# A change to a kernel

A Trainium2 kernel in Tile. Each change is traced through the code before it is run; then its result is given, and at the end why.

## The kernel

This version passes the check below. Parts that the changes do not touch are left out, as marked.

~~~python
from contextlib import ExitStack
import concourse.bass as bass
import concourse.tile as tile
from concourse import mybir
from concourse.masks import make_identity
from concourse._compat import with_exitstack
F32 = mybir.dt.float32
F32R = mybir.dt.float32r
I32 = mybir.dt.int32
AF = mybir.ActivationFunctionType
ALU = mybir.AluOpType
PSUM = bass.MemoryType.PSUM
P = 128
TB = 512
NJ = TB // P
D = 512
NK = D // P
DI = 1024
NX = DI // P
NS = 16
NH = 16
HD = 64
FF = 2048
NF = FF // P
LN_EPS = 1e-5
LOG_FLOOR = -1.0e4
EXP_MAX = 88.72283
@with_exitstack
def model_kernel(ctx: ExitStack, tc: tile.TileContext, t: dict, out: bass.AP):
    nc = tc.nc
    ctx.enter_context(nc.allow_non_contiguous_dma(reason="small parameter columns"))
    BATCH, SEQ, _ = t["L0_attn_hidden_states"].shape
    NBLK = BATCH * SEQ // TB
    BPS = SEQ // TB
    xin = t["L0_attn_hidden_states"].rearrange("b (k j p) d -> (b k) p j d", p=P, j=NJ)
# ... lines 36 to 56 stand in the diff
        return c
    def row(name, n, pool=cp, dma=nc.scalar):
        r = pool.tile([P, n], F32, tag=name, name=name)
        dma.dma_start(r, t[name].partition_broadcast(P))
        return r
# ... lines 62 to 118 stand in the diff
    nc.vector.tensor_scalar(rootA, alog, EXP_MAX, None, ALU.is_le)
    nc.vector.tensor_tensor(rootA, rootA, alog, ALU.mult)
    nc.scalar.activation(rootA, rootA, AF.Exp, scale=0.5)
    rootN = cp.tile([P, NH], F32, tag="rootN", name="rootN")
    nc.vector.tensor_scalar(rootN, rootA, -1.0, None, ALU.mult)
    def softplus(o, z, n):
        def tmp(k):
            return sp.tile([P, n], F32, tag=f"sp{k}", name=f"sp{k}", bufs=1)
        e, r, s, s2, p = (tmp(k) for k in range(5))
        nc.vector.scalar_tensor_tensor(e, z, -1.0, z, ALU.mult, ALU.min)
        nc.scalar.activation(e, e, AF.Exp)
        nc.vector.tensor_scalar(r, e, 2.0, None, ALU.add)
        nc.vector.reciprocal(r, r)
        nc.vector.tensor_tensor(s, e, r, ALU.mult)
        nc.vector.tensor_tensor(s2, s, s, ALU.mult)
        nc.vector.tensor_scalar(p, s2, 1.0 / 15.0, None, ALU.mult)
        for d in (13, 11, 9, 7, 5, 3):
            nc.vector.scalar_tensor_tensor(p, p, 1.0 / d, s2, ALU.add, ALU.mult)
        nc.vector.scalar_tensor_tensor(p, p, 1.0, s, ALU.add, ALU.mult)
        nc.vector.tensor_scalar(r, z, 0.0, None, ALU.max)
        nc.vector.scalar_tensor_tensor(o, p, 2.0, r, ALU.mult, ALU.add)
    def transposed(pool, b, bufs, tag="xT", split=False):
        kinds = [("h", F32R), ("l", F32R)] if split else [("", F32)]
        pieces = [
            pool.tile([P, NK, TB], dt, tag=tag + n, name=f"xT{n}{b}", bufs=bufs) for n, dt in kinds
        ]
        for k in range(NK):
            pt = bank("pt")
            for j in range(NJ):
                nc.tensor.transpose(
                    pt[:, j * P : (j + 1) * P], X[b][:, j, k * P : (k + 1) * P], ident
                )
            xT = pieces[0]
            if split:
                nc.scalar.copy(xT[:, k, :], pt)
                nc.vector.tensor_tensor(
                    pieces[1][:, k, :], pt, xT[:, k, :].bitcast(F32), ALU.subtract
                )
            elif k % 2:
                nc.scalar.copy(xT[:, k, :], pt)
            else:
                nc.vector.tensor_copy(xT[:, k, :], pt)
        return pieces if split else xT
    def layernorm(b):
        mv = sp.tile([P, NJ, 2], F32, tag="mv", name="mv")
        for j in range(NJ):
            st = sp.tile([P, 6], F32, tag="st", name="st", bufs=4)
            nc.vector.bn_stats(st, X[b][:, j, :])
            nc.vector.bn_aggr(mv[:, j, :], st)
        rs = sp.tile([P, NJ, 1], F32, tag="rs", name="rs")
        nc.scalar.activation(rs, mv[:, :, 1:2], AF.Sqrt, bias=eps)
        nc.vector.reciprocal(rs, rs)
        for j in range(NJ):
            nc.vector.tensor_scalar(
                X[b][:, j, :], X[b][:, j, :], mv[:, j, 0:1], rs[:, j, :],
                ALU.subtract, ALU.mult,
            )
    def causal_conv(acc, xpad, w):
        for k in range(3):
# ... lines 178 to 409 stand in the diff
    cw1 = c1.tile([P, NK, 4], F32, tag="cw1", name="cw1")
    for k in range(4):
        nc.sync.dma_start(cw1[:, :, k], t["L1_attn_conv_w"][k].rearrange("(m p) -> p m", p=P))
    cb1 = column("L1_attn_conv_b", NK, c1, nc.sync)
    apar = column("L1_attn_a_param", NK, c1, nc.sync)
    big = column("L1_attn_b_ig", NK, c1, nc.sync)
    bag = column("L1_attn_b_ag", NK, c1, nc.sync)
    bout = row("L1_attn_b_out", D, c1, nc.sync)
    gs = column("L1_ffn_gate_scale", NF, c1, nc.sync)
    us = column("L1_ffn_up_scale", NF, c1, nc.sync)
    dsc = row("L1_ffn_down_scale", D, c1, nc.sync)
    spos = c1.tile([P, NK], F32, tag="spos", name="spos")
    softplus(spos, apar, NK)
    nc.vector.tensor_scalar(spos, spos, 8.0, None, ALU.mult)
    sneg = c1.tile([P, NK], F32, tag="sneg", name="sneg")
    nc.vector.tensor_scalar(sneg, spos, -1.0, None, ALU.mult)
    GW = 512
    NG = FF // GW
    GK = GW // P
    odd = c1.tile([P, NK + 3 * NG * NK], F32, tag="odd", name="odd")
    def later_layers(exact):
        suffix = "" if exact else "g"
        WT = F32R if exact else F32
        w1 = wp.tile([P, 5, NK, D], F32, tag="wA", name="w1" + suffix)
        for i, name in enumerate(("w_x", "w_y", "w_ig", "w_ag", "w_out")):
            nc.sync.dma_start(w1[:, i], t[f"L1_attn_{name}"].rearrange("(k p) o -> p k o", p=P))
        early = ExitStack()
        ep = early.enter_context(tc.tile_pool(name="early" + suffix, bufs=1))
# ... lines 438 to 442 left out
        def load_integers(w, which, g):
            for half in range(2):
                st = ep.tile([P, 2, GW], I32, tag="st", name="st" + suffix, bufs=2)
                nc.sync.dma_start(st, sources[which][g, :, 2 * half : 2 * half + 2, :])
                for q in range(2):
                    k = 2 * half + q
                    nc.gpsimd.tensor_scalar(w[:, k, :], st[:, q, :], 1.0, -128.0, ALU.mult, ALU.add)
                    if exact:
                        junk = ep.tile([P, GW], mybir.dt.bfloat16, tag="junk", name="junkw")
                        i = NK + ("wg", "wu", "wd").index(which) * NG * NK + g * NK + k
                        nc.vector.scalar_tensor_tensor(
                            junk, st[:, q, :], -128.0, w[:, k, :].bitcast(F32),
                            ALU.add, ALU.not_equal, accum_out=odd[:, i : i + 1],
                        )
        def weights(pool, which, g):
            w = pool.tile([P, NK, GW], WT, tag=f"{which}{g}", name=f"{which}{g}{suffix}")
            load_integers(w, which, g)
            return w
        with tc.tile_pool(name="lin" + suffix, bufs=2) as lp:
            if exact:
                wf = lp.tile([P, NK, D], F32R, tag="wfr", name="wfr", bufs=1)
                for k in range(NK):
                    nc.vector.tensor_copy(wf[:, k, :], w_f0[:, k, :])
                    junk = lp.tile([P, D], mybir.dt.bfloat16, tag="junkf", name="junkf")
                    nc.vector.scalar_tensor_tensor(
                        junk, w_f0[:, k, :], 1.0, wf[:, k, :].bitcast(F32),
                        ALU.mult, ALU.not_equal, accum_out=odd[:, k : k + 1],
                    )
            else:
                wf = lp.tile([P, NK, D], F32, tag="wfr", name="wfg", bufs=1)
                nc.sync.dma_start(wf, t["L0_ffn_weight"].rearrange("(k p) o -> p k o", p=P))
            for b in range(NBLK):
                if not exact:
                    nc.sync.dma_start(X[b], x_mid[b])
                xT = transposed(lp, b, 2, split=exact)
                xT = xT if exact else [xT]
                o = lp.tile([P, NJ, D], F32, tag="o", name="o")
                ssq = sp.tile([P, NJ], F32, tag="ssq", name="ssq")
                for j in range(NJ):
                    po = bank("po")
                    for k in range(NK):
                        for q, x in enumerate(xT):
                            nc.tensor.matmul(
                                po, x[:, k, j * P : (j + 1) * P], wf[:, k, :],
                                start=(k == 0 and q == 0), stop=(k == NK - 1 and x is xT[-1]),
                            )
                    nc.vector.tensor_tensor(o[:, j, :], po, f0s, ALU.mult)
                    junk = lp.tile([P, D], F32, tag="junk", name="junk")
                    nc.scalar.activation(junk, o[:, j, :], AF.Square, accum_out=ssq[:, j : j + 1])
                norm = sp.tile([P, NJ], F32, tag="norm", name="norm")
                nc.scalar.activation(norm, ssq, AF.Sqrt)
                v = sp.tile([P, NJ], F32, tag="v", name="v")
                nc.vector.tensor_scalar(v, norm, 1e-7, None, ALU.max)
                f = sp.tile([P, NJ], F32, tag="f", name="f")
                nc.scalar.activation(f, v, AF.Tanh)
                nc.vector.tensor_scalar(v, v, 1e-7, None, ALU.add)
                nc.vector.reciprocal(v, v)
# ... lines 500 to 502 left out
                nc.vector.reciprocal(norm, norm)
                nc.vector.tensor_scalar(norm, norm, 0.99, 1.0, ALU.mult, ALU.min)
                nc.vector.tensor_tensor(f, f, norm, ALU.mult)
                for j in range(NJ):
                    nc.vector.scalar_tensor_tensor(
                        X[b][:, j, :], o[:, j, :], f[:, j : j + 1], X[b][:, j, :],
                        ALU.mult, ALU.add,
                    )
                layernorm(b)
        wg, wu, wd = ([weights(ep, which, 0)] for which in ("wg", "wu", "wd"))
        with tc.tile_pool(name="rec" + suffix, bufs=1) as rp:
            carry = rp.tile([P, NK, 3], F32, tag="carry", name="carry1")
            last = rp.tile([P, NK], F32, tag="last", name="last")
            def product(i, m, rhs):
                pm = bank("p1")
                for k in range(NK):
                    nc.tensor.matmul(
                        pm, w1[:, i, k, m * P : (m + 1) * P], rhs[:, k, :],
                        start=(k == 0), stop=(k == NK - 1),
                    )
                return pm
            def branches(b):
                xT = transposed(rp, b, 1)
                cv = rp.tile([P, NK, TB], F32, tag="cv", name="cv", bufs=2)
                y = rp.tile([P, NK, TB], F32, tag="y", name="y", bufs=2)
                for m in range(NK):
                    pm = product(0, m, xT)
                    xpad = rp.tile([P, 3 + TB], F32, tag="xpad", name="xpad1", bufs=2)
                    if b % BPS == 0:
                        nc.gpsimd.memset(xpad[:, 0:3], 0.0)
                    else:
                        nc.gpsimd.tensor_copy(xpad[:, 0:3], carry[:, m, :])
                    nc.scalar.activation(xpad[:, 3:], pm, AF.Identity, bias=bx[:, m : m + 1])
                    if b % BPS < BPS - 1:
                        nc.gpsimd.tensor_copy(carry[:, m, :], xpad[:, TB : TB + 3])
                    nc.vector.tensor_scalar(
                        cv[:, m, :], xpad[:, 3:], cw1[:, m, 3:4], cb1[:, m : m + 1],
                        ALU.mult, ALU.add,
                    )
                    causal_conv(cv[:, m, :], xpad, cw1[:, m, :])
                for m in range(NK):
                    pm = product(1, m, xT)
                    nc.scalar.activation(y[:, m, :], pm, AF.Gelu, bias=by[:, m : m + 1])
                return cv, y
            def recurrence(b, cv, y):
                first = b % BPS == 0
                gx = rp.tile([P, NK, TB], F32, tag="gx", name="gx")
                ga = rp.tile([P, NK, TB], F32, tag="ga", name="ga")
                al = rp.tile([P, NK, TB], F32, tag="al", name="al")
                for m in range(NK):
                    pm = product(2, m, cv)
                    nc.scalar.activation(gx[:, m, :], pm, AF.Sigmoid, bias=big[:, m : m + 1])
                    nc.gpsimd.tensor_tensor(gx[:, m, :], gx[:, m, :], cv[:, m, :], ALU.mult)
                for m in range(NK):
                    pm = product(3, m, cv)
                    nc.scalar.activation(ga[:, m, :], pm, AF.Sigmoid, bias=bag[:, m : m + 1])
                for m in range(NK):
                    nc.scalar.activation(al[:, m, :], ga[:, m, :], AF.Exp, scale=sneg[:, m : m + 1])
                    nc.scalar.activation(
                        ga[:, m, :], ga[:, m, :], AF.Tanh, scale=spos[:, m : m + 1]
                    )
                    a2 = rp.tile([P, TB], F32, tag="t2", name="a2", bufs=4)
                    nc.gpsimd.tensor_tensor(a2, al[:, m, :], al[:, m, :], ALU.mult)
                    nc.vector.scalar_tensor_tensor(
                        ga[:, m, :], a2, 1.0, ga[:, m, :], ALU.add, ALU.mult
                    )
                for m in range(NK):
                    nc.scalar.activation(ga[:, m, :], ga[:, m, :], AF.Sqrt)
                    if first:
# ... lines 572 to 574 left out
                    hs = rp.tile([P, TB], F32, tag="t2", name="hs", bufs=4)
                    nc.vector.tensor_tensor_scan(
                        hs, al[:, m, :], gx[:, m, :], 0.0 if first else last[:, m : m + 1],
                        ALU.mult, ALU.add,
                    )
                    if b % BPS < BPS - 1:
                        nc.vector.tensor_copy(last[:, m : m + 1], hs[:, TB - 1 : TB])
                    nc.vector.tensor_tensor(y[:, m, :], y[:, m, :], hs, ALU.mult)
            def project(b, y):
                for j in range(NJ):
                    po = bank("po")
                    for k in range(NK):
                        nc.tensor.matmul(
                            po, y[:, k, j * P : (j + 1) * P], w1[:, 4, k, :],
                            start=(k == 0), stop=(k == NK - 1),
                        )
                    r = rp.tile([P, D], F32, tag="t2", name="r1", bufs=4)
                    nc.vector.tensor_tensor(r, po, bout, ALU.add)
                    nc.gpsimd.tensor_tensor(X[b][:, j, :], X[b][:, j, :], r, ALU.add)
                layernorm(b)
            ahead = branches(0)
            for b in range(NBLK):
                cv, y = ahead
                recurrence(b, cv, y)
                if b + 1 < NBLK:
                    ahead = branches(b + 1)
                project(b, y)
        with tc.tile_pool(name="ffn" + suffix, bufs=1) as fp:
            wA = wp.tile([P, 5 * NK * D], WT, tag="wA", name="wd_xT" + suffix)
            NX4 = NK * TB
            for g in range(1, NG):
                wg.append(weights(fp, "wg", g))
                wu.append(weights(fp, "wu", g))
                w = wA[:, (g - 1) * NX4 : g * NX4].rearrange("p (k c) -> p k c", c=GW)
                load_integers(w, "wd", g)
                wd.append(w)
            pieces = [
                wA[:, i * NX4 : (i + 1) * NX4].rearrange("p (k c) -> p k c", c=TB)
                for i in ((3, 4) if exact else (3,))
            ]
            def by_channel(b):
                for k in range(NK):
                    pt = bank("pt")
                    for j in range(NJ):
                        nc.tensor.transpose(
                            pt[:, j * P : (j + 1) * P], X[b][:, j, k * P : (k + 1) * P], ident
                        )
                    nc.scalar.copy(pieces[0][:, k, :], pt)
                    if exact:
                        nc.vector.tensor_tensor(
                            pieces[1][:, k, :], pt, pieces[0][:, k, :].bitcast(F32), ALU.subtract
                        )
            def hidden(m):
                g, cols = m // GK, slice(m % GK * P, m % GK * P + P)
                pgu = []
                for w in (wg, wu):
                    pm = bank("pgu")
# ... lines 632 to 647 left out
                hh = fp.tile([P, TB], F32R, tag="hh", name="hh", bufs=3)
# ... lines 649 to 661 left out
            for b in range(NBLK):
                po = [bank(f"po{j}") for j in range(NJ)]
# ... lines 664 to 677 left out
                if exact and b == 1:
                    count = sp.tile([P, 1], F32, tag="count", name="count")
                    nc.vector.reduce_sum(count, odd, axis=mybir.AxisListType.X)
                    pc = bank("pc")
# ... lines 682 to 720 left out
~~~

## The check

Each version is built for the chip and then run in the instruction-level simulator with its race detector on. The run must end, and the outputs must be finite and agree with the reference within bounds. A version can fail by a data race, a semaphore race, a deadlock, NaN or inf, wrong values, a read of memory that it has not written, or a refusal by the build. The simulator fills memory that was never written with NaN and refuses most reads of bytes that still belong to an earlier tile. Tile gives a tile its slot at its first write; tiles of one tag take their slots in the order in which the code first writes them, while other ready work may be reordered; a deadlock over slots is found when the kernel is built.

## Change 1, to the kernel above

~~~diff
--- before.py
+++ after.py
@@ -36,21 +36,22 @@
     xout = out.rearrange("b (k j p) d -> (b k) p j d", p=P, j=NJ)
     x_mid = tc.dram_tile([NBLK, P, NJ, D], F32, name="x_mid")
     cp = ctx.enter_context(tc.tile_pool(name="const", bufs=1))
-    xp = ctx.enter_context(tc.tile_pool(name="x", bufs=1))
-    wp = ctx.enter_context(tc.tile_pool(name="w", bufs=1))
     sp = ctx.enter_context(tc.tile_pool(name="small", bufs=2))
     ps = ctx.enter_context(tc.tile_pool(name="ps", bufs=8, space=PSUM))
     def bank(name):
         return ps.tile([P, 512], F32, tag="mm", name=name)
-    X = [xp.tile([P, NJ, D], F32, tag=f"x{i}", name=f"x{i}") for i in range(NBLK)]
-    nc.sync.dma_start(X[0], xin[0])
+    first_layer = ExitStack()
+    mp = first_layer.enter_context(tc.tile_pool(name="mamba", bufs=1))
     IN_DIM = t["L0_attn_W_in"].shape[1]
-    w_in = wp.tile([P, NK, IN_DIM], F32, tag="wA", name="w_in")
+    w_in = mp.tile([P, NK, IN_DIM], F32, tag="w_in", name="w_in")
+    L = mp.tile([P, NH, TB], F32, tag="L", name="L")
+    def tokens():
+        return mp.tile([P, NJ, D], F32, tag="x", name="x", bufs=3)
+    X = [tokens() for _ in range(3)]
     w_in_src = t["L0_attn_W_in"].rearrange("(k p) c -> p k c", p=P)
-    for lo, hi in ((2 * DI, IN_DIM), (DI, 2 * DI), (0, DI)):
-        nc.sync.dma_start(w_in[:, :, lo:hi], w_in_src[:, :, lo:hi])
-    for i in range(1, NBLK):
-        nc.sync.dma_start(X[i], xin[i])
+    for j in range(0, NJ, 2):
+        nc.sync.dma_start(X[0][:, j : j + 2], xin[0][:, j : j + 2])
+    nc.scalar.dma_start(w_in[:, :, 2 * DI : IN_DIM], w_in_src[:, :, 2 * DI : IN_DIM])
     def column(name, n, pool=cp, dma=nc.scalar):
         c = pool.tile([P, n], F32, tag=name, name=name)
         dma.dma_start(c, t[name].rearrange("(m p) -> p m", p=P))
@@ -62,57 +63,52 @@
     dtb = row("L0_attn_dt_bias", NH)
     alog = row("L0_attn_A_log", NH)
     cw_src, cb_src = t["L0_attn_conv_w"], t["L0_attn_conv_b"]
+    NBC = 2 * NS
+    cwr = cp.tile([NBC, 4], F32, tag="cwr", name="cwr")
+    nc.scalar.dma_start(cwr, cw_src[DI : DI + NBC])
+    cbr = cp.tile([NBC, 1], F32, tag="cbr", name="cbr")
+    nc.scalar.dma_start(cbr, cb_src[DI : DI + NBC].rearrange("(p o) -> p o", o=1))
     cwx = cp.tile([P, NX, 4], F32, tag="cwx", name="cwx")
     nc.scalar.dma_start(cwx, cw_src[0:DI].rearrange("(m p) k -> p m k", p=P))
     cbx = cp.tile([P, NX], F32, tag="cbx", name="cbx")
     nc.scalar.dma_start(cbx, cb_src[0:DI].rearrange("(m p) -> p m", p=P))
-    cwB = cp.tile([NS, 4], F32, tag="cwB", name="cwB")
-    nc.scalar.dma_start(cwB, cw_src[DI : DI + NS])
-    cbB = cp.tile([NS, 1], F32, tag="cbB", name="cbB")
-    nc.scalar.dma_start(cbB, cb_src[DI : DI + NS].rearrange("(p o) -> p o", o=1))
-    cwC = cp.tile([P, 4], F32, tag="cwC", name="cwC")
-    cbC = cp.tile([P, 1], F32, tag="cbC", name="cbC")
-    for r in range(P // NS):
-        nc.scalar.dma_start(cwC[r * NS : (r + 1) * NS, :], cw_src[DI + NS : DI + 2 * NS])
-        nc.scalar.dma_start(
-            cbC[r * NS : (r + 1) * NS, :],
-            cb_src[DI + NS : DI + 2 * NS].rearrange("(p o) -> p o", o=1),
-        )
+    for lo in range(DI, 2 * DI, D):
+        nc.sync.dma_start(w_in[:, :, lo : lo + D], w_in_src[:, :, lo : lo + D])
     dskip = cp.tile([P, NX], F32, tag="dskip", name="dskip")
     for hh in range(2):
-        nc.scalar.dma_start(
+        nc.sync.dma_start(
             dskip[hh * HD : (hh + 1) * HD, :],
             t["L0_attn_D_skip"].rearrange("(m two) -> two m", two=2)[hh].partition_broadcast(HD),
         )
-    normw = column("L0_attn_norm_w", NX)
+    normw = column("L0_attn_norm_w", NX, dma=nc.sync)
+    nc.sync.dma_start(X[1], xin[1])
+    nc.sync.dma_start(w_in[:, :, 0:DI], w_in_src[:, :, 0:DI])
+    w_out = mp.tile([P, NX, D], F32, tag="w_out", name="w_out")
+    nc.sync.dma_start(w_out, t["L0_attn_W_out"].rearrange("(m p) o -> p m o", p=P))
+    nc.sync.dma_start(X[2], xin[2])
     ident = cp.tile([P, P], F32, tag="ident", name="ident")
     make_identity(nc, ident)
     ones = cp.tile([P, 1], F32, tag="ones", name="ones")
     nc.gpsimd.memset(ones, 1.0)
     eps = cp.tile([P, 1], F32, tag="eps", name="eps")
     nc.gpsimd.memset(eps, LN_EPS)
-    le = cp.tile([P, P], F32, tag="le", name="le")
-    nc.gpsimd.memset(le, 1.0)
-    nc.gpsimd.affine_select(
-        out=le, in_=le, compare_op=ALU.is_ge, fill=0.0, base=0,
-        pattern=[[1, P]], channel_multiplier=-1,
+    id4 = cp.tile([P, NJ, P], mybir.dt.bfloat16, tag="id4", name="id4")
+    nc.vector.tensor_copy(id4, ident.unsqueeze(1).to_broadcast([P, NJ, P]))
+    NR = 48
+    pick = cp.tile([NR, NH], F32R, tag="pick", name="pick")
+    nc.vector.tensor_tensor(pick, ident[:NR, 0:NH], ident[:NR, 32 : 32 + NH], ALU.add)
+    pickn = cp.tile([NR, NH, NS], F32R, tag="pickn", name="pickn")
+    nc.vector.tensor_copy(
+        pickn, pick.bitcast(F32).unsqueeze(2).to_broadcast([NR, NH, NS])
     )
-    gt = cp.tile([P, P], F32, tag="gt", name="gt")
-    nc.gpsimd.memset(gt, 1.0)
-    nc.gpsimd.affine_select(
-        out=gt, in_=gt, compare_op=ALU.is_gt, fill=0.0, base=0,
-        pattern=[[-1, P]], channel_multiplier=1,
+    pickc = cp.tile([NBC, 8, NS], F32, tag="pickc", name="pickc")
+    nc.vector.tensor_copy(pickc, ident[:NBC, NS:NBC].unsqueeze(1).to_broadcast([NBC, 8, NS]))
+    same = cp.tile([P, 2, HD], F32, tag="same", name="same")
+    nc.vector.tensor_reduce(
+        same[:, :, 0:1], ident.rearrange("p (r hh n) -> p hh r n", r=4, hh=2),
+        axis=mybir.AxisListType.XY, op=ALU.add,
     )
-    blk = cp.tile([P, 8, HD], F32, tag="blk", name="blk")
-    nc.gpsimd.memset(blk, 1.0)
-    nc.gpsimd.affine_select(
-        out=blk, in_=blk, compare_op=ALU.is_ge, fill=0.0, base=0,
-        pattern=[[-NS, 8], [0, HD]], channel_multiplier=1,
-    )
-    nc.gpsimd.affine_select(
-        out=blk, in_=blk, compare_op=ALU.is_ge, fill=0.0, base=NS - 1,
-        pattern=[[NS, 8], [0, HD]], channel_multiplier=-1,
-    )
+    nc.vector.tensor_copy(same[:, :, 1:HD], same[:, :, 0:1].to_broadcast([P, 2, HD - 1]))
     endless = cp.tile([P, NH], F32, tag="endless", name="endless")
     nc.vector.tensor_scalar(endless, alog, EXP_MAX, LOG_FLOOR, ALU.is_gt, ALU.mult)
     rootA = cp.tile([P, NH], F32, tag="rootA", name="rootA")
@@ -178,232 +174,252 @@
             nc.vector.scalar_tensor_tensor(
                 acc, xpad[:, k : k + TB], w[:, k : k + 1], acc, ALU.mult, ALU.add
             )
-    w_f0 = wp.tile([P, NK, D], F32, tag="wF", name="w_f0")
-    with tc.tile_pool(name="mamba", bufs=1) as mp:
-        w_out = mp.tile([P, NX, D], F32, tag="w_out", name="w_out")
-        nc.sync.dma_start(w_out, t["L0_attn_W_out"].rearrange("(m p) o -> p m o", p=P))
-        nc.sync.dma_start(w_f0, t["L0_ffn_weight"].rearrange("(k p) o -> p k o", p=P))
+    for m in range(NX):
+        nc.gpsimd.tensor_scalar(
+            w_out[:, m, :], w_out[:, m, :], normw[:, m : m + 1], 1.0, ALU.mult, ALU.mult
+        )
+    carry = mp.tile([P, NX + 1, 3], F32, tag="carry", name="carry")
+    a2 = mp.tile([P, NJ, NR], F32, tag="a2", name="a2")
+    nc.vector.memset(a2, 0.0)
+    zeros = mp.tile([P, P], F32, tag="zeros", name="zeros")
+    nc.vector.memset(zeros, 0.0)
+    def tmp(name):
+        return mp.tile([P, TB], F32, tag="tmp", name=name, bufs=6)
+    def convolved(pm, n, b, row, w, bias, dst, xpad):
+        if b % BPS == 0:
+            nc.gpsimd.memset(xpad[:n, 0:3], 0.0)
+        else:
+            nc.gpsimd.tensor_copy(xpad[:n, 0:3], carry[:n, row, :])
+        acc = tmp("acc")
+        nc.scalar.activation(acc[:n, :], pm[:n, :], AF.Identity, bias=bias, scale=w[:, 3:4])
+        if b % BPS < BPS - 1:
+            nc.gpsimd.tensor_copy(carry[:n, row, :], xpad[:n, TB : TB + 3])
+        causal_conv(acc[:n, :], xpad[:n, :], w)
+        nc.scalar.activation(dst, acc[:n, :], AF.Silu)
+    def in_proj(xT, lo, n, name):
+        pm = bank(name)
+        for k in range(NK):
+            nc.tensor.matmul(
+                pm[:n, :], w_in[:, k, lo : lo + n], xT[:, k, :],
+                start=(k == 0), stop=(k == NK - 1),
+            )
+        return pm
+    def pieces(x):
+        r = mp.tile([NR, TB], F32R, tag="rows", name="rows", bufs=2)
+        nc.vector.tensor_copy(r, x)
+        nc.vector.tensor_tensor(r[32:NR], x[32:NR], r[32:NR].bitcast(F32), ALU.subtract)
+        return r
+    def project(b):
+        if b >= 3:
+            X.append(tokens())
+            nc.sync.dma_start(X[b], xin[b])
+        xT = transposed(mp, b, 2)
+        pm = in_proj(xT, 2 * DI, NR, "pbc")
+        rows = mp.tile([P, 3 + TB], F32, tag="xpad", name="rpad", bufs=2)
+        nc.scalar.copy(rows[:NR, 3:], pm[:NR, :])
+        pdt = bank("pdt")
+        for j in range(NJ):
+            nc.tensor.transpose(
+                pdt[:, j * NH : (j + 1) * NH], rows[32:NR, 3 + j * P : 3 + (j + 1) * P],
+                ident[32:NR, 32:NR],
+            )
+        z = sp.tile([P, NJ, NH], F32, tag="z", name="z")
+        nc.vector.tensor_tensor(
+            z, pdt[:, : NJ * NH].rearrange("p (j h) -> p j h", h=NH),
+            dtb.unsqueeze(1).to_broadcast([P, NJ, NH]), ALU.add,
+        )
+        dt = sp.tile([P, NJ, NH], F32, tag="dt", name="dt")
+        softplus(
+            dt.rearrange("p j h -> p (j h)"), z.rearrange("p j h -> p (j h)"), NJ * NH
+        )
+        a = sp.tile([P, NJ, NH], F32, tag="a", name="a")
+        nc.vector.tensor_tensor(a, dt, rootA.unsqueeze(1).to_broadcast([P, NJ, NH]), ALU.mult)
+        nc.vector.scalar_tensor_tensor(
+            a, a, 1.0e18, rootN.unsqueeze(1).to_broadcast([P, NJ, NH]), ALU.min, ALU.mult
+        )
+        nc.vector.tensor_tensor(a, a, endless.unsqueeze(1).to_broadcast([P, NJ, NH]), ALU.min)
+        for lo in (0, 32):
+            nc.vector.tensor_scalar(a2[:, :, lo : lo + NH], a, LOG_FLOOR, None, ALU.max)
+        pa = bank("pa")
+        for j in range(NJ):
+            nc.tensor.transpose(pa[:NR, j * P : (j + 1) * P], a2[:, j, :], ident)
+        dA, cum = tmp("dA")[:NR], tmp("cum")[:NR]
+        nc.scalar.activation(dA, pa[:NR, :], AF.Exp)
+        for j in range(NJ):
+            w = slice(j * P, (j + 1) * P)
+            nc.vector.tensor_tensor_scan(
+                cum[:, w], dA[:, w], zeros[:NR], 1.0, ALU.mult, ALU.add
+            )
+        nc.vector.memset(dA.rearrange("r (j t) -> r j t", t=P)[:, :, 0:1], 0.0)
+        r = pieces(dA)
+        rc = pieces(cum)
+        BC = tmp("BC")[:NBC]
+        convolved(pm, NBC, b, NX, cwr, cbr, BC, rows)
+        pc = bank("pc")
+        nc.tensor.matmul(
+            pc, pickc.rearrange("r h n -> r (h n)"), BC, start=True, stop=True
+        )
+        CT = mp.tile([P, TB], F32, tag="CT", name="CT")
+        nc.scalar.copy(CT, pc)
+        pgm = bank("pgm")
+        pbt = bank("pbt")
+        for j in range(NJ):
+            s = slice(j * P, (j + 1) * P)
+            nc.tensor.matmul(pgm[:, s], BC[:NS, s], CT[:NS, s], start=True, stop=True)
+            nc.tensor.transpose(pbt[:, j * NS : (j + 1) * NS], BC[:NS, s], ident[:NS, :NS])
+        gm = mp.tile([P, TB], F32, tag="gm", name="gm")
+        nc.scalar.copy(gm, pgm)
+        bt = sp.tile([P, NJ, NS], F32, tag="bt", name="bt", bufs=1)
+        nc.vector.tensor_copy(bt, pbt[:, : NJ * NS].rearrange("p (j n) -> p j n", n=NS))
+        cdec = mp.tile([P, 2, TB], F32, tag="cdec", name="cdec")
+        over = sp.tile([P, 2, NJ], F32, tag="over", name="over")
+        for q in range(2):
+            pe = bank("pe")
+            nc.tensor.matmul(
+                pe, pickn[:, 8 * q : 8 * q + 8, :].rearrange("r h n -> r (h n)"), rc,
+                start=True, stop=True,
+            )
+            nc.vector.tensor_tensor(cdec[:, q, :], pe, CT, ALU.mult)
+            nc.vector.tensor_copy(
+                over[:, q, :].unsqueeze(2),
+                pe.rearrange("p (j t) -> p j t", t=P)[:, :, P - 1 : P],
+            )
+        xc = mp.tile([P, NX, TB], F32, tag="xc", name="xc", bufs=2)
+        bdec = mp.tile([P, NJ, NH, NS], F32, tag="bdec", name="bdec")
         for m in range(NX):
-            nc.gpsimd.tensor_scalar(
-                w_out[:, m, :], w_out[:, m, :], normw[:, m : m + 1], 1.0, ALU.mult, ALU.mult
-            )
-        w_c = mp.tile([P, NK, 8, NS], F32, tag="w_c", name="w_c")
-        for k in range(NK):
-            nc.vector.tensor_copy(
-                w_c[:, k],
-                w_in[:, k, 2 * DI + NS : 2 * DI + 2 * NS].unsqueeze(1).to_broadcast([P, 8, NS]),
-            )
-        carry = mp.tile([P, NX + 2, 3], F32, tag="carry", name="carry")
-        H = None
-        for b in range(NBLK):
-            first = b % BPS == 0
-            xT = transposed(mp, b, 1)
-            pdt = bank("pdt")
-            for j in range(NJ):
-                for k in range(NK):
-                    nc.tensor.matmul(
-                        pdt[:, j * NH : (j + 1) * NH],
-                        xT[:, k, j * P : (j + 1) * P],
-                        w_in[:, k, 2 * DI + 2 * NS : IN_DIM],
-                        start=(k == 0),
-                        stop=(k == NK - 1),
-                    )
-            z = sp.tile([P, NJ, NH], F32, tag="z", name="z")
-            nc.vector.tensor_tensor(
-                z, pdt[:, : NJ * NH].rearrange("p (j h) -> p j h", h=NH),
-                dtb.unsqueeze(1).to_broadcast([P, NJ, NH]), ALU.add,
-            )
-            dt = sp.tile([P, NJ, NH], F32, tag="dt", name="dt")
-            softplus(
-                dt.rearrange("p j h -> p (j h)"), z.rearrange("p j h -> p (j h)"), NJ * NH
-            )
-            a = sp.tile([P, NJ, NH], F32, tag="a", name="a")
-            nc.vector.tensor_tensor(a, dt, rootA.unsqueeze(1).to_broadcast([P, NJ, NH]), ALU.mult)
+            pm = in_proj(xT, DI + m * P, P, "px")
+            xpad = mp.tile([P, 3 + TB], F32, tag="xpad", name="xpad", bufs=2)
+            nc.scalar.copy(xpad[:, 3:], pm)
+            convolved(pm, P, b, m, cwx[:, m, :], cbx[:, m : m + 1], xc[:, m, :], xpad)
+            for h in (2 * m, 2 * m + 1):
+                pl = bank("pl")
+                nc.tensor.matmul(
+                    pl, pick[:, h : h + 1].to_broadcast([NR, P]), r, start=True, stop=True
+                )
+                nc.vector.tensor_tensor_scan(
+                    L[:, h, :], pl, id4.rearrange("p j t -> p (j t)"), 0.0, ALU.mult, ALU.add
+                )
+            if m % 2:
+                w = slice(2 * m - 2, 2 * m + 2)
+                ends = L[:, w, :].rearrange("p h (j t) -> p j h t", t=P)[:, :, :, P - 1 : P]
+                nc.vector.tensor_tensor(
+                    bdec[:, :, w, :], ends.to_broadcast([P, NJ, 4, NS]),
+                    bt.unsqueeze(2).to_broadcast([P, NJ, 4, NS]), ALU.mult,
+                )
+                for h in range(2 * m - 2, 2 * m + 2):
+                    nc.gpsimd.tensor_tensor(L[:, h, :], L[:, h, :], gm, ALU.mult)
+        return xT, dt, cdec, over, bdec, xc
+    def recur(b, H, dt, cdec, over, bdec, xc):
+        for c in range(NJ):
+            s = slice(c * P, (c + 1) * P)
+            first = b % BPS == 0 and c == 0
+            dtx = []
+            for q in range(2):
+                dtx.append(mp.tile([P, 8, HD], F32, tag="dtx", name="dtx", bufs=3))
+                w = slice(4 * q, 4 * q + 4)
+                pt = bank("pxt")
+                for i in range(4):
+                    nc.tensor.transpose(pt[:, i * P : (i + 1) * P], xc[:, 4 * q + i, s], ident)
+                nc.vector.tensor_tensor(
+                    dtx[q], pt.rearrange("p (h d) -> p h d", d=HD),
+                    dt[:, c, 8 * q : 8 * q + 8].unsqueeze(2).to_broadcast([P, 8, HD]), ALU.mult,
+                )
+                nc.gpsimd.tensor_tensor(
+                    xc[:, w, s], xc[:, w, s], dskip[:, w].unsqueeze(2).to_broadcast([P, 4, P]),
+                    ALU.mult,
+                )
+            for q in range(2):
+                w = slice(4 * q, 4 * q + 4)
+                py = bank("py").rearrange("p (i t) -> p i t", t=P)
+                if not first:
+                    for i in range(4):
+                        r = slice(32 * i, 32 * i + 32)
+                        nc.tensor.matmul(
+                            py[:, i, :], H[r, q, :], cdec[r, q, s], start=(i == 0), stop=False,
+                            skip_group_check=True,
+                        )
+                for i in range(4):
+                    for hh in range(2):
+                        h = 8 * q + 2 * i + hh
+                        nc.tensor.matmul(
+                            py[hh * HD : (hh + 1) * HD, i, :], dtx[q][:, 2 * i + hh, :], L[:, h, s],
+                            start=(first and i == 0), stop=(i == 3), skip_group_check=True,
+                        )
+                nc.vector.tensor_tensor(xc[:, w, s], xc[:, w, s], py, ALU.add)
+            if b % BPS < BPS - 1 or c < NJ - 1:
+                pst = bank("pst")
+                for q in range(2):
+                    for i in range(4):
+                        h = 8 * q + 2 * i
+                        nc.tensor.matmul(
+                            pst[32 * i : 32 * i + 32, q * P : (q + 1) * P],
+                            bdec[:, c, h : h + 2, :].rearrange("p h n -> p (h n)"),
+                            dtx[q][:, 2 * i : 2 * i + 2, :].rearrange("p h d -> p (h d)"),
+                            start=True, stop=True, tile_position=(0, 32 * i),
+                        )
+                Hn = mp.tile([P, 2, P], F32, tag="H", name="H", bufs=2)
+                nc.vector.tensor_tensor(
+                    Hn, pst[:, : 2 * P].rearrange("p (q d) -> p q d", q=2),
+                    same.rearrange("p h d -> p (h d)").unsqueeze(1).to_broadcast([P, 2, P]),
+                    ALU.mult,
+                )
+                if not first:
+                    for q in range(2):
+                        nc.vector.scalar_tensor_tensor(
+                            Hn[:, q, :], H[:, q, :], over[:, q, c : c + 1], Hn[:, q, :],
+                            ALU.mult, ALU.add,
+                        )
+                H = Hn
+        return H
+    def conclude(b, xT, xc):
+        sums = mp.tile([P, TB], F32, tag="sums", name="sums")
+        for m in range(NX):
+            pm = in_proj(xT, m * P, P, "pg")
+            g = tmp("g")
+            nc.scalar.activation(g, pm, AF.Silu)
+            nc.vector.tensor_tensor(xc[:, m, :], xc[:, m, :], g, ALU.mult)
+            sq = sums if m == 0 else tmp("sq")
+            nc.scalar.activation(sq, xc[:, m, :], AF.Square)
+            if m:
+                nc.gpsimd.tensor_tensor(sums, sums, sq, ALU.add)
+        pss = bank("pss")
+        for j in range(NJ):
+            nc.tensor.matmul(
+                pss[:, j : j + 1], sums[:, j * P : (j + 1) * P], ones, start=True, stop=True
+            )
+        rms = sp.tile([P, NJ], F32, tag="rms", name="rms")
+        nc.scalar.activation(rms, pss[:, :NJ], AF.Sqrt, bias=eps, scale=1.0 / DI)
+        nc.vector.reciprocal(rms, rms)
+        for j in range(NJ):
+            po = bank("po")
+            for m in range(NX):
+                nc.tensor.matmul(
+                    po, xc[:, m, j * P : (j + 1) * P], w_out[:, m, :],
+                    start=(m == 0), stop=(m == NX - 1),
+                )
             nc.vector.scalar_tensor_tensor(
-                a, a, 1.0e18, rootN.unsqueeze(1).to_broadcast([P, NJ, NH]), ALU.min, ALU.mult
-            )
-            nc.vector.tensor_tensor(a, a, endless.unsqueeze(1).to_broadcast([P, NJ, NH]), ALU.min)
-            nc.vector.tensor_scalar(a, a, LOG_FLOOR, None, ALU.max)
-            arep = sp.tile([P, NJ * NH, NS], F32, tag="arep", name="arep", bufs=1)
-            nc.vector.tensor_copy(
-                arep,
-                a.rearrange("p j h -> p (j h)").unsqueeze(2).to_broadcast([P, NJ * NH, NS]),
-            )
-            BT = mp.tile([NS, TB], F32, tag="BT", name="BT")
-            CT = mp.tile([P, TB], F32, tag="CT", name="CT")
-            xc = mp.tile([P, NX, TB], F32, tag="xc", name="xc")
-            g = mp.tile([P, NX, TB], F32, tag="g", name="g")
-            def in_proj(weights, n, name):
-                pm = bank(name)
-                for k in range(NK):
-                    nc.tensor.matmul(
-                        pm[:n, :], weights(k), xT[:, k, :], start=(k == 0), stop=(k == NK - 1)
-                    )
-                return pm
-            for m in range(-2, NX):
-                if m == -2:
-                    n, w, bias, dst = NS, cwB, cbB, BT
-                    weights = lambda k: w_in[:, k, 2 * DI : 2 * DI + NS]
-                elif m == -1:
-                    n, w, bias, dst = P, cwC, cbC, CT
-                    weights = lambda k: w_c[:, k].rearrange("p h n -> p (h n)")
-                else:
-                    n, w, bias, dst = P, cwx[:, m, :], cbx[:, m : m + 1], xc[:, m, :]
-                    weights = lambda k: w_in[:, k, DI + m * P : DI + (m + 1) * P]
-                pm = in_proj(weights, n, "px")
-                xpad = mp.tile([P, 3 + TB], F32, tag="xpad", name="xpad", bufs=2)
-                if first:
-                    nc.gpsimd.memset(xpad[:n, 0:3], 0.0)
-                else:
-                    nc.gpsimd.tensor_copy(xpad[:n, 0:3], carry[:n, m + 2, :])
-                nc.scalar.copy(xpad[:n, 3:], pm[:n, :])
-                acc = mp.tile([P, TB], F32, tag="acc", name="acc", bufs=2)
-                nc.scalar.activation(
-                    acc[:n, :], pm[:n, :], AF.Identity, bias=bias, scale=w[:, 3:4]
-                )
-                if b % BPS < BPS - 1:
-                    nc.gpsimd.tensor_copy(carry[:n, m + 2, :], xpad[:n, TB : TB + 3])
-                causal_conv(acc[:n, :], xpad[:n, :], w)
-                nc.scalar.activation(dst, acc[:n, :], AF.Silu)
-            for m in range(NX):
-                pm = in_proj(lambda k: w_in[:, k, m * P : (m + 1) * P], P, "pg")
-                nc.scalar.activation(g[:, m, :], pm, AF.Silu)
-            ssq = sp.tile([P, NJ], F32, tag="ssq", name="ssq")
-            if first:
-                H = mp.tile([P, 2, 8 * HD], F32, tag="H", name="H", bufs=2)
-                nc.gpsimd.memset(H, 0.0)
-            def decays(c):
-                s = slice(c * P, (c + 1) * P)
-                pe = bank("pe")
-                for u in range(2):
-                    nc.tensor.matmul(
-                        pe[:, u * P : (u + 1) * P],
-                        arep[:, c * NH + u * 8 : c * NH + u * 8 + 8, :].rearrange("p h n -> p (h n)"),
-                        le, start=True, stop=True,
-                    )
-                nc.tensor.matmul(pe[:, 2 * P : 2 * P + NH], gt, a[:, c, :], start=True, stop=True)
-                ec = mp.tile([P, 2 * P + NH], F32, tag="ec", name="ec", bufs=2)
-                nc.scalar.activation(ec, pe[:, : 2 * P + NH], AF.Exp)
-                cdec = mp.tile([P, 2, P], F32, tag="cdec", name="cdec", bufs=2)
-                nc.vector.tensor_tensor(
-                    cdec, ec[:, : 2 * P].rearrange("p (u i) -> p u i", u=2),
-                    CT[:, s].unsqueeze(1).to_broadcast([P, 2, P]), ALU.mult,
-                )
-                pg = bank("pgm")
-                nc.tensor.matmul(pg[:, :P], BT[:, s], CT[:NS, s], start=True, stop=True)
-                nc.tensor.transpose(pg[:, P : P + NS], BT[:, s], ident[:NS, :NS])
-                gm = mp.tile([P, P], F32, tag="gm", name="gm", bufs=2)
-                nc.vector.tensor_tensor(gm, pg[:, :P], le, ALU.mult)
-                bdec = mp.tile([P, NH, NS], F32, tag="bdec", name="bdec", bufs=2)
-                nc.vector.tensor_tensor(
-                    bdec, pg[:, P : P + NS].unsqueeze(1).to_broadcast([P, NH, NS]),
-                    ec[:, 2 * P :].unsqueeze(2).to_broadcast([P, NH, NS]), ALU.mult,
-                )
-                dtx = mp.tile([P, NH, HD], F32, tag="dtx", name="dtx", bufs=2)
-                for q in range(2):
-                    px = bank("pxt")
-                    for m in range(4):
-                        nc.tensor.transpose(px[:, m * P : (m + 1) * P], xc[:, 4 * q + m, s], ident)
-                    nc.vector.tensor_tensor(
-                        dtx[:, 8 * q : 8 * q + 8, :], px.rearrange("p (h d) -> p h d", d=HD),
-                        dt[:, c, 8 * q : 8 * q + 8].unsqueeze(2).to_broadcast([P, 8, HD]), ALU.mult,
-                    )
-                return ec, cdec, gm, bdec, dtx
-            def mixers(c, gm, q2):
-                mats = []
-                for q in (2 * q2, 2 * q2 + 1):
-                    r = mp.tile([P, 4, P], F32, tag="r", name="r", bufs=2)
-                    nc.gpsimd.tensor_tensor(
-                        r, le.unsqueeze(1).to_broadcast([P, 4, P]),
-                        a[:, c, 4 * q : 4 * q + 4].unsqueeze(2).to_broadcast([P, 4, P]), ALU.mult,
-                    )
-                    pd = bank("pd")
-                    nc.tensor.matmul(pd, gt, r.rearrange("p h i -> p (h i)"), start=True, stop=True)
-                    mat = mp.tile([P, 4, P], F32, tag="mat", name="mat", bufs=6)
-                    nc.scalar.activation(mat.rearrange("p h i -> p (h i)"), pd, AF.Exp)
-                    nc.vector.tensor_tensor(
-                        mat, mat, gm.unsqueeze(1).to_broadcast([P, 4, P]), ALU.mult
-                    )
-                    mats.append(mat)
-                return mats
-            def outputs(c, q, H, cdec, dtx, mats, sq):
-                s = slice(c * P, (c + 1) * P)
-                py = bank("py").rearrange("p (i t) -> p i t", t=P)
-                for i in range(4):
-                    nc.tensor.matmul(
-                        py[:, i, :], H[:, q, i * P : (i + 1) * P], cdec[:, q, :],
-                        start=True, stop=False,
-                    )
-                    for hh in range(2):
-                        h = 2 * i + hh
-                        nc.tensor.matmul(
-                            py[hh * HD : (hh + 1) * HD, i, :], dtx[:, 8 * q + h, :],
-                            mats[h // 4][:, h % 4, :], start=False, stop=True,
-                        )
-                for i in range(4):
-                    m = 4 * q + i
-                    nc.vector.scalar_tensor_tensor(
-                        xc[:, m, s], xc[:, m, s], dskip[:, m : m + 1], py[:, i, :],
-                        ALU.mult, ALU.add,
-                    )
-                w = slice(4 * q, 4 * q + 4)
-                nc.vector.tensor_tensor(g[:, w, s], g[:, w, s], xc[:, w, s], ALU.mult)
-                nc.gpsimd.tensor_tensor(sq[:, w, :], g[:, w, s], g[:, w, s], ALU.mult)
-            def advance(H, ec, bdec, dtx):
-                Hn = mp.tile([P, 2, 8 * HD], F32, tag="H", name="H", bufs=2)
-                for u in range(2):
-                    pst = bank("pst")
-                    nc.tensor.matmul(
-                        pst, bdec[:, 8 * u : 8 * u + 8, :].rearrange("p h n -> p (h n)"),
-                        dtx[:, 8 * u : 8 * u + 8, :].rearrange("p h d -> p (h d)"),
-                        start=True, stop=True,
-                    )
-                    add = mp.tile([P, 8 * HD], F32, tag="add", name="add")
-                    nc.vector.tensor_tensor(add, pst, blk.rearrange("p h d -> p (h d)"), ALU.mult)
-                    nc.vector.scalar_tensor_tensor(
-                        Hn[:, u, :], H[:, u, :], ec[:, u * P + P - 1 : u * P + P], add,
-                        ALU.mult, ALU.add,
-                    )
-                return Hn
-            nxt = decays(0)
-            low, high = (mixers(0, nxt[2], q) for q in range(2))
-            for c in range(NJ):
-                ec, cdec, gm, bdec, dtx = nxt
-                more = c + 1 < NJ
-                if more:
-                    nxt = decays(c + 1)
-                    low_next = mixers(c + 1, nxt[2], 0)
-                sq = mp.tile([P, NX, P], F32, tag="sq", name="sq")
-                outputs(c, 0, H, cdec, dtx, low, sq)
-                if more:
-                    high_next = mixers(c + 1, nxt[2], 1)
-                outputs(c, 1, H, cdec, dtx, high, sq)
-                if more or b % BPS < BPS - 1:
-                    H = advance(H, ec, bdec, dtx)
-                pss = bank("pss")
-                for m in range(NX):
-                    nc.tensor.matmul(
-                        pss[:, 0:1], sq[:, m, :], ones, start=(m == 0), stop=(m == NX - 1)
-                    )
-                nc.scalar.copy(ssq[:, c : c + 1], pss[:, 0:1])
-                if more:
-                    low, high = low_next, high_next
-            rms = sp.tile([P, NJ], F32, tag="rms", name="rms")
-            nc.scalar.activation(rms, ssq, AF.Sqrt, bias=eps, scale=1.0 / DI)
-            nc.vector.reciprocal(rms, rms)
-            for j in range(NJ):
-                po = bank("po")
-                for m in range(NX):
-                    nc.tensor.matmul(
-                        po, g[:, m, j * P : (j + 1) * P], w_out[:, m, :],
-                        start=(m == 0), stop=(m == NX - 1),
-                    )
-                nc.vector.scalar_tensor_tensor(
-                    X[b][:, j, :], po, rms[:, j : j + 1], X[b][:, j, :], ALU.mult, ALU.add
-                )
-            layernorm(b)
-            nc.sync.dma_start(x_mid[b], X[b])
+                X[b][:, j, :], po, rms[:, j : j + 1], X[b][:, j, :], ALU.mult, ALU.add
+            )
+        layernorm(b)
+        nc.sync.dma_start(x_mid[b], X[b])
+    H = None
+    ended = []
+    for b in range(NBLK):
+        xT, dt, cdec, over, bdec, xc = project(b)
+        H = recur(b, H, dt, cdec, over, bdec, xc)
+        if ended:
+            conclude(*ended.pop())
+        ended.append((b, xT, xc))
+    conclude(*ended.pop())
+    first_layer.close()
+    xp = ctx.enter_context(tc.tile_pool(name="x", bufs=1))
+    X = [xp.tile([P, NJ, D], F32, tag=f"x{i}", name=f"x{i}") for i in range(NBLK)]
+    w_f0 = xp.tile([P, NK, D], F32, tag="wF", name="w_f0")
+    nc.sync.dma_start(w_f0, t["L0_ffn_weight"].rearrange("(k p) o -> p k o", p=P))
+    for b in range(NBLK):
+        nc.sync.dma_start(X[b], x_mid[b])
     c1 = ctx.enter_context(tc.tile_pool(name="const1", bufs=1))
+    wp = ctx.enter_context(tc.tile_pool(name="w", bufs=1))
     f0s = row("L0_ffn_scale", D, c1, nc.sync)
     by = column("L1_attn_b_y", NK, c1, nc.sync)
     bx = column("L1_attn_b_x", NK, c1, nc.sync)
~~~

### Trace

1. Hunks in order.
- Hunk 1: pools `x` and `w` leave the top; pool `mamba` opens under `first_layer`, holding `w_in` (own tag), `L` [128,16,512] and three `X` tiles on tag `x` (bufs=3). `w_in[:, :, 2*DI:]` loads on the scalar queue.
- Hunk 2: `cwr`/`cbr` (32 rows) replace `cwB`, `cwC`, `cbB`, `cbC`. `le`, `gt`, `blk` go. New constants: `id4` (bf16), `pick` and `pickn` (F32R, 48 rows), `pickc`, `same`. `w_out` loads early.
- Hunk 3: layer 0 becomes `project`, `recur`, `conclude`, with `conclude` one block late. New tags: `tmp` (6), `rows` (2), `xc` (2), `dtx` (3), `H` (2), `a2`, `zeros`, `sums`. `X` is reallocated and reloaded from `x_mid`; `w_f0` moves to `xp`.

2. SBUF, bytes per partition, pool `mamba`. `IN_DIM` = 2048+32+16 = 2096, since `dt` has 16 columns from `2*DI+2*NS`.
- `w_in` 33536, `L` 32768, `x` 24576, `w_out` 16384, `xT` 16384, `xc` 32768: 156416.
- `tmp` 12288, `rows` 4096, `xpad` about 4160, `CT` 2048, `gm` 2048, `cdec` 4096, `bdec` 4096: 32832.
- `dtx` 6144, `H` 2048, `sums` 2048, `a2` 768, `zeros` 512, `carry` about 128: 11648.
- Pool total about 200896.
- `const`: `ident` 512, `id4` 1024, `pickn` 1024, `pickc` 512, `same` 512, small columns about 900: about 4500.
- `small`: `z`, `dt`, `a` 1536, `sp0..4` 1280, `bt` 256, the rest about 600: about 3700.
- Sum about 209100. The Trainium skill, SBUF, gives about 208 KiB usable, 212992 bytes. The margin is near 3.8 KiB; it fits, narrowly, with padding only estimated.
- The later layers keep their earlier tiles, and `mamba` is closed before them.

3. `pick`: `tensor_tensor(pick, ident[:NR, 0:NH], ident[:NR, 32:32+NH], add)`. Both inputs start at partition 0. Row r holds a one at column r for r<16 and at column r−32 for r in 32..47; rows 16..31 are zero. In `pieces`, `x[32:NR]` and `r[32:NR]` both start at partition 32, one quadrant. The matmul against `pick` therefore sums the rounded part (rows 0..15) and the residual (rows 32..47).

4. Are rows 16..31 of `dA` defined? `memset(a2, 0.0)` covers columns 16..31, and only columns 0..15 and 32..47 are rewritten. The transpose fills `pa[:48]`, Exp gives 1.0 on those rows, and `pick` multiplies them by zero. All finite.

5. `pdt`: the transpose reads `rows[32:48, ...]` with `ident[32:48, 32:48]`, both from partition 32. `rows[:NR, 3:]` is written first by `nc.scalar.copy`. The four transposes share one row tile and write columns 0..63 of one bank. `convolved(pm, NBC, b, NX, ...)` uses `carry[:32, 8, :]`, inside NX+1 = 9 rows, written when `b % BPS < BPS-1` and read on the following block only.

6. Scans. `cum` = dA·state + 0 from 1.0 per chunk, a running product. It reads `dA` before the memset of column 0 of each chunk, a write Tile orders after those reads. For `L`, state = `pl`·state + `id4`; the zero at each chunk start resets it, so L[s,t] is the product of dA over s+1..t for t≥s and zero below. That replaces the mask `le`, so the unmasked `gm` is right. `ends` takes L[s,127] before the gpsimd multiply by `gm`, in program order. For m=1, `w` = 0..3; for m=7, 12..15.

7. Slots.
- `tmp`: `dA`, `cum`, `acc`, `BC` are first written in that order; at most four are live, with 6 slots.
- `xpad`: `rows` holds one slot until its convolution, before m=0.
- `x`: `project(3)` needs the slot of X[0], freed by the store in `conclude(0)`, which the code places after `recur(1)`.
- `xT` and `xc`: block 2 takes block 0's slot; `conclude(0)` precedes `project(2)`.
- `dtx`: chunk c+1's second tile waits on `pst` of chunk c, which needs nothing later.
- PSUM: `pm` ("pbc") lives across `pdt` and `pa`, three banks of eight.
Every wait points backwards in program order, so no cycle forms.

8. State layout. `pickn[:, 8q:8q+8]` puts head 8q+h on partitions 16h..16h+15, and `CT` via `pickc` repeats C the same way. `pst[32i:32i+32, q*128:...]` holds heads 8q+2i and 8q+2i+1. `same` views `ident` columns as r·32 + hh·16 + n and reduces over r and n, giving one where hh = (p mod 32) div 16, which masks the cross-head blocks. Each `pst` matmul has `start=True, stop=True` on its own quadrant and columns. The Trainium skill, PSUM, states that a start clears bits and not data, so q=1 leaves q=0 intact.

9. `py` flags.
- First chunk: i=0, hh=0 starts on partitions 0..63 and hh=1 on 64..127. Later i find their bits clear and overwrite.
- Other chunks: the `H` matmul for i=0 starts on all 128 partitions, i=1..3 overwrite cleared columns, and the `dtx` matmuls accumulate onto set bits.
The arithmetic of the bits is sound.

10. Do the four `H` matmuls collide? `r = slice(32*i, 32*i+32)`, operands `H[r, q, :]` and `cdec[r, q, s]`, K=32. The Trainium skill, TensorE, states that operands starting at partitions 0, 32, 64, 96 land in distinct row groups and run concurrently. The outputs `py[:, 0..3, :]` are columns 0..127, 128..255, 256..383 and 384..511 of the single tile `bank("py")`, on all four quadrants. The PSUM page warns that different row tiles writing one bank × quadrant need software synchronisation and raise the collision error. Tile gives two TensorE writes queue order only, which does not suffice across row tiles; its remedy of one PSUM tile per row tile is absent here. `skip_group_check=True` adds no wait. The removed code used full-K matmuls `H[:, q, i*P:(i+1)*P]` and had no such pair. First occurrence: b=0, c=1, q=0, between i=0 and i=1, since `first` is true only for c=0.

11. The `pst` matmuls at `tile_position=(0, 32*i)` are column tiles on disjoint quadrants, which that page allows. The `dtx` matmuls into `py` use column tiles 0 and 64 with full K.

12. Tail. `x_mid[b]` is stored in `conclude` and reloaded after `first_layer.close()`, through a Tile DRAM tile. `w_f0` loads before its reader in `later_layers`. Lines 682 to 720 are left out and are not judged.

13. Weighing. Space fits by a few KiB and the F32R operand forms are a lesser build risk; neither shows a certain refusal. Values, first writes and slots close. The unsynchronised row-tile writes into bank `py` stand on every schedule from the second chunk of block 0. The forecast is a PSUM bank conflict, reported as a data race.

Verdict before the run: it fails with a data race (chance of passing: 24 in 100).

### Result

The version failed with a data race.

~~~text
PsumBankConflict: PSUM bank conflict (core 0): PE WRITE(py_519) and the earlier PE WRITE(py_519) both use PSUM bank 1, partitions 0-31, and nothing orders them: the earlier instruction is PE instruction #128 and engine PE is only synchronized with PE instructions through #119. PSUM collision: two Tensor Engine matmuls from different row tiles (stationary operands at SBUF partitions 0 and 32, tiling mode 32x128) write the same PSUM bank quadrant (partitions 0-127 and 0-127) without ordering. The PE array runs different row tiles of one tiling mode concurrently; on trn2 this is NRT error 1004 (PSUM_COLLISION) at 4 or more fp32 columns per matmul and silently wrong sums at 1-2 columns.
Prior Instruction I-520 :  PE Matmult wait:S[DVE_49]>=101 out=[dt.float32@py_519_set:[[512, 128], [1, 128]]] in=[dt.float32@cdec_256_set+128:[[1024, 32], [1, 128]], dt.float32@H_501_set:[[256, 32], [1, 128]]] start_tensor_calc=True stop_tensor_calc=False tile_size=(32, 128) tile_position=(0, 0) 
Current Instruction I-521 :  PE Matmult out=[dt.float32@py_519_set+128:[[512, 128], [1, 128]]] in=[dt.float32@cdec_256_set+32896:[[1024, 32], [1, 128]], dt.float32@H_501_set+8192:[[256, 32], [1, 128]]] start_tensor_calc=False stop_tensor_calc=False tile_size=(32, 128) tile_position=(32, 0) 
~~~

## Trying a fix

Step 10 found this fault. I-520 and I-521 are its pair i=0 and i=1 of chunk c=1, q=0: `cdec` offsets 128 and 32896 (32·1024+128), row tiles 0 and 32, one tile `py_519`. Each row tile needs its own bank.

~~~diff
--- before.py
+++ after.py
@@ -331,10 +331,10 @@
             for q in range(2):
                 w = slice(4 * q, 4 * q + 4)
-                py = bank("py").rearrange("p (i t) -> p i t", t=P)
+                py = [bank("py") for _ in range(4)]
                 if not first:
                     for i in range(4):
                         r = slice(32 * i, 32 * i + 32)
                         nc.tensor.matmul(
-                            py[:, i, :], H[r, q, :], cdec[r, q, s], start=(i == 0), stop=False,
+                            py[i][:, :P], H[r, q, :], cdec[r, q, s], start=True, stop=False,
                             skip_group_check=True,
                         )
@@ -343,8 +343,10 @@
                         h = 8 * q + 2 * i + hh
                         nc.tensor.matmul(
-                            py[hh * HD : (hh + 1) * HD, i, :], dtx[q][:, 2 * i + hh, :], L[:, h, s],
-                            start=(first and i == 0), stop=(i == 3), skip_group_check=True,
-                        )
-                nc.vector.tensor_tensor(xc[:, w, s], xc[:, w, s], py, ALU.add)
+                            py[i][hh * HD : (hh + 1) * HD, :P], dtx[q][:, 2 * i + hh, :], L[:, h, s],
+                            start=first, stop=True, skip_group_check=True,
+                        )
+                for i in range(4):
+                    m = 4 * q + i
+                    nc.vector.tensor_tensor(xc[:, m, s], xc[:, m, s], py[i][:, :P], ALU.add)
             if b % BPS < BPS - 1 or c < NJ - 1:
                 pst = bank("pst")
~~~

The four live `py` tiles cannot share a bank, so no two row tiles of the `H` matmuls meet in one. Each bank now starts its own group: `H` over 128 partitions, or the two `dtx` halves when `first`. Two values of q can hold all eight PSUM slots, but every release is a vector add placed earlier than the next first write, so no cycle forms. SBUF totals stay. The remaining risk is a later fault that the first one hid. Chance of passing: 80 in 100.

The patched version passed the check.

The pass confirms that one bank for each `i` removes the conflict, and that the new `start` flags give right values in the simulator; it was not run on a chip. The patch cures the fault and keeps the compact `H`. It gives up the shared bank: each `q` now takes four PSUM slots, uses 128 of 512 columns in each, and makes four vector adds for one.

## Why change 1 failed

The deciding rule is on the PSUM page that step 10 cites: different row tiles may not access one bank at the same time, and software must synchronise them. Disjoint columns do not help. The old kernel contracted `H[:, q, i * P : (i + 1) * P]` over all 128 partitions, so no second row tile existed.

The fault is not only the simulator's: at 4 or more fp32 columns per matmul, and here there are 128, the page gives error 1004 (not run on a chip).

The trace in hindsight. Step 10 decided it, and it holds. Step 1 lists `xc`, `dtx` and `H` among the new tags, which is false: the old kernel had all three, `xc` with one buffer and `dtx` and `H` with two. The verdict does not rest on that. The sums in step 2 recount to 156416, 32832, 11648 and 200896. The `const` and `small` parts of that step were estimates, and `IN_DIM` was inferred because the shape is not printed. The run reached the simulator, so the build accepted both the space and the F32R operands, which settles the two doubts in step 13. The patched version changes only the `py` block, so the check found no other fault in the rest of the change. Step 9's flags for `py` were rewritten by the repair and were not run to a result.

To carry over. When a change cuts a matmul's contraction into slices that fall on different row tiles, such as 32 partitions each at different start partitions, check whether those matmuls write the same bank and quadrant of PSUM. If they do, in one tiling mode, and nothing orders them, each row tile needs its own bank, or a wait or an explicit drain between them, even where the columns are disjoint.
